# Interleaving of query, weight and max-unit pieces in the opening schedule of a hand-synchronised Perceiver kernel

A Trainium2 kernel in raw Bass, reviewed for correctness before it was run.

## The reference

~~~python
import numpy as np
import jax
import jax.numpy as jnp
def _softmax(x, axis=-1):
    return jax.nn.softmax(x, axis=axis)
def _gelu(x):
    return jax.nn.gelu(x, approximate=True)
def _silu(x):
    return jax.nn.silu(x)
def _sigmoid(x):
    return jax.nn.sigmoid(x)
def _layernorm(x, axis=-1, eps=1e-05):
    m = jnp.mean(x, axis=axis, keepdims=True)
    v = jnp.var(x, axis=axis, keepdims=True)
    return (x - m) / jnp.sqrt(v + eps)
def _scatter_add(tgt, idx, src, axis=0):
    return tgt.at[idx].add(src)
def _segment_sum(src, seg, n):
    return jax.ops.segment_sum(src, seg, n)
kernel_name = 'mk_perceiver_d1_seqx_r8_4116b9'
def setup_inputs(seed: int=0):
    np.random.seed(seed)
    _w = jnp.asarray
    def _rec_inputs():
        import jax
        import jax.numpy as jnp
        _rk = jax.random.key(seed)
        x = -0.000125 + 0.9999 * jax.random.normal(jax.random.fold_in(_rk, 1), (4, 128, 128), jnp.float32)
        _lenS = 128 - jax.random.randint(jax.random.fold_in(_rk, 7), (4,), 0, max(1, 128 // 4) + 1, jnp.int32)
        _lenS2 = 2048 - jax.random.randint(jax.random.fold_in(_rk, 8), (4,), 0, max(1, 2048 // 4) + 1, jnp.int32)
        _ctx_1024P = jax.random.normal(jax.random.fold_in(_rk, 11), (4, 16, 128), jnp.float32)
        _ctx_1024c = jax.random.dirichlet(jax.random.fold_in(_rk, 511), 0.3 * jnp.ones((16,), jnp.float32), (4, 2048))
        _ctx_1024t = jnp.einsum('bsk,bkd->bsd', _ctx_1024c, _ctx_1024P)
        _ctx_1024t = _ctx_1024t * jax.lax.rsqrt(jnp.mean(jnp.square(_ctx_1024t)) + 1e-12) * 0.953939
        ctx_1024 = -0.000514642 + 1.00011 * (_ctx_1024t + 0.3 * jax.random.normal(jax.random.fold_in(_rk, 611), (4, 2048, 128), jnp.float32))
        _validS = jnp.arange(128)[None, :] < _lenS[:, None]
        _validS2 = jnp.arange(2048)[None, :] < _lenS2[:, None]
        _causal = jnp.tril(jnp.ones((128, 128), dtype=bool))
        mask_BxS2_bf1 = jnp.ones((4, 2048), dtype=bool)
        return (x, ctx_1024, mask_BxS2_bf1)
    x, ctx_1024, mask_BxS2_bf1 = _rec_inputs()
    def _L0_xattn_setup():
        import jax, jax.numpy as jnp
        import numpy as np
        EPS = 1e-06
        NUM_HEADS = 16
        DIM_HEADS = 64
        def _ln(x, scale, bias):
            mu = jnp.mean(x, axis=-1, keepdims=True)
            var = jnp.mean(jnp.square(x - mu), axis=-1, keepdims=True)
            return (x - mu) * jax.lax.rsqrt(var + EPS) * scale + bias
        key = jax.random.key(seed)
        ks = jax.random.split(key, 8)
        b, n, m, dim, ctx_dim = (8, 512, 32, 128, 128)
        inner = NUM_HEADS * DIM_HEADS
        x = jax.random.normal(ks[0], (b, n, dim), dtype=jnp.float32)
        context = jax.random.normal(ks[1], (b, m, ctx_dim), dtype=jnp.float32)
        mask = jnp.ones((b, m), dtype=bool)
        Wq = jax.random.normal(ks[2], (dim, inner), dtype=jnp.float32) / np.sqrt(dim)
        Wkv = jax.random.normal(ks[3], (ctx_dim, 2 * inner), dtype=jnp.float32) / np.sqrt(ctx_dim)
        null_kv = jax.random.normal(ks[4], (2, DIM_HEADS), dtype=jnp.float32)
        Wo = jax.random.normal(ks[5], (inner, dim), dtype=jnp.float32) / np.sqrt(inner)
        return {'x': x, 'context': context, 'mask': mask, 'ln1_s': jnp.ones((dim,), jnp.float32), 'ln1_b': jnp.zeros((dim,), jnp.float32), 'lnc_s': jnp.ones((ctx_dim,), jnp.float32), 'lnc_b': jnp.zeros((ctx_dim,), jnp.float32), 'Wq': Wq, 'Wkv': Wkv, 'null_kv': null_kv, 'Wo': Wo, 'lno_s': jnp.ones((dim,), jnp.float32), 'lno_b': jnp.zeros((dim,), jnp.float32)}
    _L0_xattn_all = _L0_xattn_setup()
    _L0_xattn_in = {k: v for k, v in _L0_xattn_all.items() if k in ('ln1_s', 'ln1_b', 'lnc_s', 'lnc_b', 'Wq', 'Wkv', 'null_kv', 'Wo', 'lno_s', 'lno_b')}
    del _L0_xattn_all
    def _L0_attn_setup():
        import jax, jax.numpy as jnp
        import numpy as np
        D_MODEL = 128
        N_HEAD = 16
        D_HEAD = D_MODEL // N_HEAD
        N_CTX = 256
        ROPE_BASE = 10000.0
        SCALE = 1
        def _rope_cache(seq_len, d_head, dtype=jnp.float32):
            inv_freq = 1.0 / ROPE_BASE ** (jnp.arange(0, d_head, 2, dtype=jnp.float32) / d_head)
            t = jnp.arange(seq_len, dtype=jnp.float32)
            freqs = jnp.outer(t, inv_freq)
            emb = jnp.concatenate([freqs, freqs], -1)
            cos = jnp.cos(emb)[None, :, None, :].astype(dtype)
            sin = jnp.sin(emb)[None, :, None, :].astype(dtype)
            return (cos, sin)
        def _apply_rope(x, cos, sin):
            x_even = x[..., 0::2]
            x_odd = x[..., 1::2]
            x_rot = jnp.stack([-x_odd, x_even], axis=-1).reshape(x.shape)
            return x * cos + x_rot * sin
        def _rmsnorm(x, w):
            eps = jnp.finfo(x.dtype).eps
            var = jnp.mean(jnp.square(x), axis=-1, keepdims=True)
            return x * jax.lax.rsqrt(var + eps) * w
        key = jax.random.key(seed)
        ks = jax.random.split(key, 9)
        B, S = (2, N_CTX)
        x = jax.random.normal(ks[0], (B, S, D_MODEL), jnp.float32)
        s = 0.02
        Wq = jax.random.normal(ks[1], (D_MODEL, D_MODEL), jnp.float32) * s
        bq = jax.random.normal(ks[2], (D_MODEL,), jnp.float32) * s
        Wk = jax.random.normal(ks[3], (D_MODEL, D_MODEL), jnp.float32) * s
        bk = jax.random.normal(ks[4], (D_MODEL,), jnp.float32) * s
        Wv = jax.random.normal(ks[5], (D_MODEL, D_MODEL), jnp.float32) * s
        bv = jax.random.normal(ks[6], (D_MODEL,), jnp.float32) * s
        Wo = jax.random.normal(ks[7], (D_MODEL, D_MODEL), jnp.float32) * s
        norm_w = jnp.ones((D_HEAD,), jnp.float32)
        return {'x': x, 'Wq': Wq, 'bq': bq, 'Wk': Wk, 'bk': bk, 'Wv': Wv, 'bv': bv, 'Wo': Wo, 'norm_w': norm_w}
    _L0_attn_all = _L0_attn_setup()
    _L0_attn_in = {k: v for k, v in _L0_attn_all.items() if k in ('Wq', 'bq', 'Wk', 'bk', 'Wv', 'bv', 'Wo', 'norm_w')}
    del _L0_attn_all
    def _L0_ffn_setup():
        import jax, jax.numpy as jnp
        import numpy as np
        MICRO_BATCHES = 2
        TOP_K = 2
        LN_EPS = 1e-05
        B, S, D = (4, 512, 128)
        E = 8
        DFF = 4 * D
        def _layernorm(x, g, b):
            mu = jnp.mean(x, axis=-1, keepdims=True)
            var = jnp.mean(jnp.square(x - mu), axis=-1, keepdims=True)
            return (x - mu) * jax.lax.rsqrt(var + LN_EPS) * g + b
        key = jax.random.key(seed)
        ks = jax.random.split(key, 12)
        sd = 1.0 / np.sqrt(D)
        sf = 1.0 / np.sqrt(DFF)
        return {'x': jax.random.normal(ks[0], (B, S, D), dtype=jnp.float32), 'ln_g': jnp.ones((D,), jnp.float32), 'ln_b': jnp.zeros((D,), jnp.float32), 'attn_w': jax.random.normal(ks[1], (D, D), jnp.float32) * sd, 'attn_b': jnp.zeros((D,), jnp.float32), 'gate_w': jax.random.normal(ks[2], (D, E), jnp.float32) * sd, 'w1': jax.random.normal(ks[3], (E, D, DFF), jnp.float32) * sd, 'b1': jnp.zeros((E, DFF), jnp.float32), 'w2': jax.random.normal(ks[4], (E, DFF, D), jnp.float32) * sf, 'b2': jnp.zeros((E, D), jnp.float32), 'next_w': jax.random.normal(ks[5], (D, D), jnp.float32) * sd, 'next_b': jnp.zeros((D,), jnp.float32)}
    _L0_ffn_all = _L0_ffn_setup()
    _L0_ffn_in = {k: v for k, v in _L0_ffn_all.items() if k in ('ln_g', 'ln_b', 'attn_w', 'attn_b', 'gate_w', 'w1', 'b1', 'w2', 'b2', 'next_w', 'next_b')}
    del _L0_ffn_all
    return {'x': x, 'ctx_1024': ctx_1024, 'mask_BxS2_bf1': mask_BxS2_bf1, 'L0_xattn_ln1_s': _L0_xattn_in['ln1_s'], 'L0_xattn_ln1_b': _L0_xattn_in['ln1_b'], 'L0_xattn_lnc_s': _L0_xattn_in['lnc_s'], 'L0_xattn_lnc_b': _L0_xattn_in['lnc_b'], 'L0_xattn_Wq': _L0_xattn_in['Wq'], 'L0_xattn_Wkv': _L0_xattn_in['Wkv'], 'L0_xattn_null_kv': _L0_xattn_in['null_kv'], 'L0_xattn_Wo': _L0_xattn_in['Wo'], 'L0_xattn_lno_s': _L0_xattn_in['lno_s'], 'L0_xattn_lno_b': _L0_xattn_in['lno_b'], 'L0_attn_Wq': _L0_attn_in['Wq'], 'L0_attn_bq': _L0_attn_in['bq'], 'L0_attn_Wk': _L0_attn_in['Wk'], 'L0_attn_bk': _L0_attn_in['bk'], 'L0_attn_Wv': _L0_attn_in['Wv'], 'L0_attn_bv': _L0_attn_in['bv'], 'L0_attn_Wo': _L0_attn_in['Wo'], 'L0_attn_norm_w': _L0_attn_in['norm_w'], 'L0_ffn_ln_g': _L0_ffn_in['ln_g'], 'L0_ffn_ln_b': _L0_ffn_in['ln_b'], 'L0_ffn_attn_w': _L0_ffn_in['attn_w'], 'L0_ffn_attn_b': _L0_ffn_in['attn_b'], 'L0_ffn_gate_w': _L0_ffn_in['gate_w'], 'L0_ffn_w1': _L0_ffn_in['w1'], 'L0_ffn_b1': _L0_ffn_in['b1'], 'L0_ffn_w2': _L0_ffn_in['w2'], 'L0_ffn_b2': _L0_ffn_in['b2'], 'L0_ffn_next_w': _L0_ffn_in['next_w'], 'L0_ffn_next_b': _L0_ffn_in['next_b']}
def reference(x, ctx_1024, mask_BxS2_bf1, L0_xattn_ln1_s, L0_xattn_ln1_b, L0_xattn_lnc_s, L0_xattn_lnc_b, L0_xattn_Wq, L0_xattn_Wkv, L0_xattn_null_kv, L0_xattn_Wo, L0_xattn_lno_s, L0_xattn_lno_b, L0_attn_Wq, L0_attn_bq, L0_attn_Wk, L0_attn_bk, L0_attn_Wv, L0_attn_bv, L0_attn_Wo, L0_attn_norm_w, L0_ffn_ln_g, L0_ffn_ln_b, L0_ffn_attn_w, L0_ffn_attn_b, L0_ffn_gate_w, L0_ffn_w1, L0_ffn_b1, L0_ffn_w2, L0_ffn_b2, L0_ffn_next_w, L0_ffn_next_b):
    import jax
    import jax.numpy as jnp
    def _L0_xattn_ref(x, context, mask, ln1_s, ln1_b, lnc_s, lnc_b, Wq, Wkv, null_kv, Wo, lno_s, lno_b):
        import jax, jax.numpy as jnp
        import numpy as np
        EPS = 1e-06
        NUM_HEADS = 16
        DIM_HEADS = 64
        def _ln(x, scale, bias):
            mu = jnp.mean(x, axis=-1, keepdims=True)
            var = jnp.mean(jnp.square(x - mu), axis=-1, keepdims=True)
            return (x - mu) * jax.lax.rsqrt(var + EPS) * scale + bias
        b, n, _ = x.shape
        h, d = (NUM_HEADS, DIM_HEADS)
        scale = h ** (-0.5)
        xn = _ln(x, ln1_s, ln1_b)
        cn = _ln(context, lnc_s, lnc_b)
        q = xn @ Wq
        kv = cn @ Wkv
        k, v = jnp.split(kv, 2, axis=-1)
        def to_heads(t):
            return t.reshape(t.shape[0], t.shape[1], h, d).transpose(0, 2, 1, 3)
        q, k, v = (to_heads(q), to_heads(k), to_heads(v))
        nk = jnp.broadcast_to(null_kv[0], (b, h, 1, d))
        nv = jnp.broadcast_to(null_kv[1], (b, h, 1, d))
        k = jnp.concatenate((nk, k), axis=2)
        v = jnp.concatenate((nv, v), axis=2)
        sim = jnp.einsum('bhid,bhjd->bhij', q * scale, k)
        mfull = jnp.pad(mask, ((0, 0), (1, 0)), constant_values=True)[:, None, None, :]
        max_neg = -jnp.finfo(sim.dtype).max
        sim = jnp.where(mfull, sim, max_neg)
        attn = jax.nn.softmax(sim, axis=-1)
        out = jnp.einsum('bhij,bhjd->bhid', attn, v)
        out = out.transpose(0, 2, 1, 3).reshape(b, n, h * d)
        out = out @ Wo
        return _ln(out, lno_s, lno_b)
    def _L0_attn_ref(x, Wq, bq, Wk, bk, Wv, bv, Wo, norm_w):
        import jax, jax.numpy as jnp
        import numpy as np
        D_MODEL = 128
        N_HEAD = 16
        D_HEAD = D_MODEL // N_HEAD
        N_CTX = 256
        ROPE_BASE = 10000.0
        SCALE = 1
        def _rope_cache(seq_len, d_head, dtype=jnp.float32):
            inv_freq = 1.0 / ROPE_BASE ** (jnp.arange(0, d_head, 2, dtype=jnp.float32) / d_head)
            t = jnp.arange(seq_len, dtype=jnp.float32)
            freqs = jnp.outer(t, inv_freq)
            emb = jnp.concatenate([freqs, freqs], -1)
            cos = jnp.cos(emb)[None, :, None, :].astype(dtype)
            sin = jnp.sin(emb)[None, :, None, :].astype(dtype)
            return (cos, sin)
        def _apply_rope(x, cos, sin):
            x_even = x[..., 0::2]
            x_odd = x[..., 1::2]
            x_rot = jnp.stack([-x_odd, x_even], axis=-1).reshape(x.shape)
            return x * cos + x_rot * sin
        def _rmsnorm(x, w):
            eps = jnp.finfo(x.dtype).eps
            var = jnp.mean(jnp.square(x), axis=-1, keepdims=True)
            return x * jax.lax.rsqrt(var + eps) * w
        B, S, _ = x.shape
        split = lambda t: t.reshape(B, S, N_HEAD, D_HEAD)
        q = split(x @ Wq.T + bq)
        k = split(x @ Wk.T + bk)
        v = split(x @ Wv.T + bv)
        cos, sin = _rope_cache(S, D_HEAD, x.dtype)
        q = _apply_rope(_rmsnorm(q, norm_w), cos, sin)
        k = _apply_rope(_rmsnorm(k, norm_w), cos, sin)
        scores = jnp.einsum('bqhd,bkhd->bhqk', q, k)
        causal = jnp.tril(jnp.ones((S, S), x.dtype))
        pattern = jnp.square(scores / D_HEAD) * causal
        z = jnp.einsum('bhqk,bkhd->bqhd', pattern, v).reshape(B, S, D_MODEL)
        return x + z @ Wo.T * SCALE
    def _L0_ffn_ref(x, ln_g, ln_b, attn_w, attn_b, gate_w, w1, b1, w2, b2, next_w, next_b):
        import jax, jax.numpy as jnp
        import numpy as np
        MICRO_BATCHES = 2
        TOP_K = 2
        LN_EPS = 1e-05
        B, S, D = (4, 512, 128)
        E = 8
        DFF = 4 * D
        def _layernorm(x, g, b):
            mu = jnp.mean(x, axis=-1, keepdims=True)
            var = jnp.mean(jnp.square(x - mu), axis=-1, keepdims=True)
            return (x - mu) * jax.lax.rsqrt(var + LN_EPS) * g + b
        Bx, Sx, Dx = x.shape
        N = Bx * Sx
        x_flat = x.reshape(N, Dx)
        x_attn = _layernorm(x_flat, ln_g, ln_b) @ attn_w + attn_b + x_flat
        logits = x_attn @ gate_w
        _ = jax.lax.top_k(logits, TOP_K)
        tpe = N // (MICRO_BATCHES * E)
        g = x_attn.reshape(MICRO_BATCHES, E, tpe, Dx)
        h = jax.nn.gelu(jnp.einsum('metd,edf->metf', g, w1) + b1[None, :, None, :], approximate=False)
        y = jnp.einsum('metf,efd->metd', h, w2) + b2[None, :, None, :]
        out = jax.nn.gelu(y @ next_w + next_b, approximate=False)
        return out.reshape(Bx, Sx, Dx)
    x = x + _L0_xattn_ref(_layernorm(x, axis=-1), ctx_1024, mask_BxS2_bf1, L0_xattn_ln1_s, L0_xattn_ln1_b, L0_xattn_lnc_s, L0_xattn_lnc_b, L0_xattn_Wq, L0_xattn_Wkv, L0_xattn_null_kv, L0_xattn_Wo, L0_xattn_lno_s, L0_xattn_lno_b)
    x = x + _L0_attn_ref(_layernorm(x, axis=-1), L0_attn_Wq, L0_attn_bq, L0_attn_Wk, L0_attn_bk, L0_attn_Wv, L0_attn_bv, L0_attn_Wo, L0_attn_norm_w)
    x = x + _L0_ffn_ref(_layernorm(x, axis=-1), L0_ffn_ln_g, L0_ffn_ln_b, L0_ffn_attn_w, L0_ffn_attn_b, L0_ffn_gate_w, L0_ffn_w1, L0_ffn_b1, L0_ffn_w2, L0_ffn_b2, L0_ffn_next_w, L0_ffn_next_b)
    return x
_drawn_inputs = setup_inputs
def setup_inputs(seed=0):
    import zlib
    import numpy as np
    out = dict(_drawn_inputs(seed))
    spreads = {'L0_xattn_ln1_s': (1.0, 0.2),
     'L0_xattn_ln1_b': (0.0, 0.1),
     'L0_xattn_lnc_s': (1.0, 0.2),
     'L0_xattn_lnc_b': (0.0, 0.1),
     'L0_xattn_lno_s': (1.0, 0.2),
     'L0_xattn_lno_b': (0.0, 0.1),
     'L0_attn_norm_w': (1.0, 0.2),
     'L0_ffn_ln_g': (1.0, 0.2),
     'L0_ffn_ln_b': (0.0, 0.415),
     'L0_ffn_attn_b': (0.0, 0.45),
     'L0_ffn_b1': (0.0, 0.426),
     'L0_ffn_b2': (0.0, 0.305),
     'L0_ffn_next_b': (0.0, 0.28)}
    factors = {'L0_xattn_null_kv': 3.08, 'L0_attn_bq': 4.612, 'L0_attn_bk': 4.894}
    for name, (base, spread) in spreads.items():
        noise = np.random.default_rng([zlib.crc32(name.encode()), seed]).standard_normal(out[name].shape)
        drawn = base * np.exp(spread * noise) if base else spread * noise
        out[name] = jnp.asarray(drawn.astype(out[name].dtype))
    for name, factor in factors.items():
        out[name] = (out[name] * factor).astype(out[name].dtype)
    return out
~~~

## The kernel before

This version passed the check below.

Parts that the change does not touch are left out, as marked.

~~~python
from contextlib import ExitStack
import numpy as np
import concourse.bass as bass
from concourse import mybir
ALU = mybir.AluOpType
ACT = mybir.ActivationFunctionType
AX_X = mybir.AxisListType.X
F32 = mybir.dt.float32
F16 = mybir.dt.float16
U8 = mybir.dt.uint8
P = 128
B = 4
NCTX = 2048
JT = NCTX // P
NT = B * JT
H, DH = 16, 64
HT = H * DH // P
GH = 8
NG = B * H // GH
GW = GH * P
NHEADS = B * H
PAIRS = NG * JT // 2
AHEAD = 9
LATE = NHEADS - AHEAD
SHIFT = 60000.0
QSCALE = H ** -0.5
H2, D2 = 16, 8
E, FF = 8, 512
FT = FF // P
TE = 32
WSCALE = 64.0
W = B * P
(V_LN1S, V_LN1B, V_LNCS, V_LNCB, V_G, V_B, V_AB, V_NK, V_NV, V_B1) = range(10)
V_B2 = V_B1 + E * FT
NVEC = V_B2 + E
R_BQKV, R_NEXTB, R_LNOS, R_LNOB, R_NW = 0, 3 * P, 4 * P, 5 * P, 6 * P
NROW = R_NW + D2
M_AW, M_NEXT, M_ATTN = 0, 4, 5
def build(nc, x, ctx_in, mask, Wq, Wkv, Wo, w1, w2, vectors, spread, squares, rope, out):
    with ExitStack() as ctx:
        def sb(name, shape, dt=F32):
            return ctx.enter_context(nc.sbuf_tensor(name, shape, dt))
        sems = {}
        def S(name):
            if name not in sems:
                sems[name] = ctx.enter_context(nc.semaphore(name))
            return sems[name]
        cx = sb("cx", [P, NT, P])
        ch = sb("ch", [P, NT, P], F16)
        cl = sb("cl", [P, NT, P], F16)
        cTh = sb("cTh", [P, NT, P], F16)
        cTl = sb("cTl", [P, NT, P], F16)
        qh = sb("qh", [P, NHEADS * P], F16)
        ql = sb("ql", [P, NHEADS * P], F16)
        early = sb("early", [P, 6144])
        w2_sb = sb("w2_sb", [P, E, FT, P])
        p32 = sb("p32", [P, 2, GW])
        ph = sb("ph", [P, 2, GW], F16)
        pl = sb("pl", [P, 2, GW], F16)
        wvo = sb("wvo", [P, H, P + 1])
        wqT = p32[:, 0, :].rearrange("p (t n) -> p t n", t=HT)
        xn = p32[:, 1, 0:512].rearrange("p (b n) -> p b n", b=B)
        vrow = p32[0:NVEC, 1, 512:640]
        mrow = p32[0:NT, 1, 640:768]
        xnT = ph[:, :, :].rearrange("p s n -> p (s n)").bitcast(F32)[:, 0:W]
        aw_in = pl[:, :, :].rearrange("p s n -> p (s n)").bitcast(F32)[:, 0:4 * P].rearrange("p (k n) -> p k n", k=4)
        osum = cx[:, :, :].rearrange("p t d -> p (t d)")
        wkv = early[:, 0:2048]
        wq = early[:, 2048:3072]
        wo = early[:, 3072:4096].rearrange("p (t n) -> p t n", t=HT)
        wkT = early[:, 4096:5120].rearrange("p (t d) -> p t d", t=HT)
        wvT = early[:, 5120:6144].rearrange("p (t d) -> p t d", t=HT)
        absorb = early[:, 0:2048].rearrange("p (h d) -> p h d", h=H)
        wo_sum = w2_sb[:, 2]
        w1h = early[:, 0:2048].bitcast(F16).rearrange("p (e t n) -> p e t n", e=E, t=FT)
        w1l = early[:, 2048:4096].bitcast(F16).rearrange("p (e t n) -> p e t n", e=E, t=FT)
        w_stage = early[:, 4096:6144]
        w2f = w2_sb[:, :, :, :].rearrange("p e t n -> p (e t n)").bitcast(F16)
        w2h = w2f[:, 0:4096].rearrange("p (e t n) -> p e t n", e=E, t=FT)
        w2l = w2f[:, 4096:8192].rearrange("p (e t n) -> p e t n", e=E, t=FT)
        gp_sum = w2_sb[:, 0:2].rearrange("p a t n -> p (a t n)").rearrange("p (t n) -> p t n", t=JT)
        gp_sq = w2_sb[:, 4:8].rearrange("p a t n -> p (a t n)").rearrange("p (t n) -> p t n", t=JT)
        x_sb = sb("x_sb", [P, B, P])
        xb = x_sb
        col = sb("col", [P, NVEC])
        mrow8 = sb("mrow8", [NT, P], U8)
        mcol = sb("mcol", [P, NT])
        ident = sb("ident", [P, P])
        dmat = sb("dmat", [P, P])
        lmat = sb("lmat", [P, P])
        causal = sb("causal", [P, P])
        awT = sb("awT", [P, 4 * P])
        rowb = sb("rowb", [P, NROW])
        bqkv, nextb = rowb[:, R_BQKV:R_NEXTB], rowb[:, R_NEXTB:R_LNOS]
        lnos, lnob, nw = rowb[:, R_LNOS:R_LNOB], rowb[:, R_LNOB:R_NW], rowb[:, R_NW:NROW]
        late_w = sb("late_w", [P, 2, P])
        nextw, attnw = late_w[:, 0, :], late_w[:, 1, :]
        wm = sb("wm", [P, 3])
        rp = sb("rp", [P, 2 * D2])
        cosw = sb("cosw", [P, D2])
        sinw = sb("sinw", [P, D2])
        eps = sb("eps", [P, 5])
        qbias = sb("qbias", [P, 1])
        nullm = sb("nullm", [P, H])
        nk4 = sb("nk4", [P, 1])
        nvb = sb("nvb", [P, P])
        c0 = sb("c0", [P, P])
        stats = sb("stats", [P, JT, 6])
        stats2 = sb("stats2", [P, B, 6])
        mv = sb("mv", [P, JT, 2])
        mv2 = sb("mv2", [P, B, 2])
        sd = sb("sd", [P, JT])
        sd2 = sb("sd2", [P, B])
        rs = sb("rs", [P, JT])
        rs2 = sb("rs2", [P, B])
        sd3 = sb("sd3", [P, B])
        rs3 = sb("rs3", [P, B])
        rmask = sb("rmask", [P, JT])
        nmr = sb("nmr", [P, JT])
        gp_col = sb("gp_col", [P, 4, JT])
        mhalf = sb("mhalf", [P, JT])
        nneg = sb("nneg", [P, NHEADS])
        mx = sb("mx", [P, 2, 2])
        mt = sb("mt", [P, 1])
        mall = sb("mall", [P, NHEADS], F16)
        den = sb("den", [P, NHEADS])
        pnull = sb("pnull", [P, NHEADS])
        ps = ctx.enter_context(nc.psum_tensor("ps", [P, 8, 512], F32))
        psf = ps[:, :, :].rearrange("p a n -> p (a n)")
        SC = [psf[:, 0:GW], psf[:, GW:2 * GW]]
        OB = psf[:, 2 * GW:3 * GW]
        MB = psf[:, 3 * GW:4 * GW]
        arena = [t[:, :, :].rearrange("p t d -> p (t d)").bitcast(F32) for t in (ch, cl, cTh, cTl)]
        zs = [a_[:, 0:2048].rearrange("p (h n) -> p h n", h=H) for a_ in (arena[0], arena[2])]
        y3 = arena[0][:, 2048:2560].rearrange("p (b n) -> p b n", b=B)
        yh = arena[0][:, 2560:3072].rearrange("p (b n) -> p b n", b=B)
        x1 = arena[1][:, 0:512].rearrange("p (b n) -> p b n", b=B)
        u = arena[1][:, 512:1024].rearrange("p (b n) -> p b n", b=B)
        x1u = arena[1][:, 1024:1536].rearrange("p (b n) -> p b n", b=B)
        uT = arena[1][:, 1536:2048]
        ident16 = arena[1][:, 2048:2048 + P // 2].bitcast(F16)
        zT = arena[1][:, 2112:2624]
        y_part = arena[1][:, 2624:2752]
        rden = arena[1][:, 2816:2880]
        qk = arena[2][:, 2048:3072]
        vz = arena[3][:, 0:2048]
        cross = arena[3][:, 2048:2560]
        qk_sq = arena[3][:, 2560:3072]
        val = osum[:, 0:512]
        qk_r = osum[:, 512:1536]
        rms = osum[:, 1536:1664]
        lateh = ql[:, :].rearrange("p (a n) -> p a n", a=2)
        st = lateh[:, 0, :].rearrange("p (b s h c) -> p b s h c", b=B, s=2, h=H2)
        stT = lateh[:, 1, :].rearrange("p (b s g n) -> p b s g n", b=B, s=2, g=4)
        patt = qh[:, :].bitcast(F32).rearrange("p (s n) -> p s n", s=4)
        w3 = arena[1][:, 0:512].rearrange("p (b n) -> p b n", b=B)
        wh = arena[1][:, 512:1024].rearrange("p (b n) -> p b n", b=B)
        x2 = arena[1][:, 3072:3584].rearrange("p (b n) -> p b n", b=B)
        wnT = arena[1][:, 3584:4096]
        xaT = arena[0][:, 2048:2560]
        xah = arena[0][:, 2560:2816].bitcast(F16)
        xal = arena[0][:, 2816:3072].bitcast(F16)
        hgh = arena[2][:, 0:1024].bitcast(F16)
        hgl = arena[2][:, 1024:2048].bitcast(F16)
        hb = ql[:, :].bitcast(F32)[:, 0:2048]
        hg = ql[:, :].bitcast(F32)[:, 2048:4096]
        yT = arena[0][:, 0:512]
        fo = arena[0][:, 512:1024].rearrange("p (b n) -> p b n", b=B)
        fg = arena[0][:, 1024:1536].rearrange("p (b n) -> p b n", b=B)
        fin = arena[0][:, 1536:2048].rearrange("p (b n) -> p b n", b=B)
        ST_BANK = [4, 5, 5, 7]
        def by_parity(banks):
            return banks.rearrange("p (o j n) -> p o j n", o=2, n=P)
        def head_order(cols):
            return cols.rearrange("p (j o n) -> p o j n", o=2, n=P)
        UNITS = 2 * GH
        QP = H // 2
        pieces = [("Q", k) for k in range(QP)] + [("W", 0), ("W", 1), ("C", 0)]
        opening = pieces[0:2]
        for unit in range(UNITS):
            opening.append(("u", unit))
            if unit % 2 and unit // 2 + 2 < len(pieces):
                opening.append(pieces[unit // 2 + 2])
        opening += pieces[UNITS // 2 + 2:]
        def of_pair(flat, k):
            return flat.rearrange("p (b h n) -> p h b n", b=B, h=H)[:, 2 * k:2 * k + 2]
        def heads_first(banks):
            return banks.rearrange("p (h b n) -> p h b n", h=2, b=B)
        block = ctx.enter_context(nc.Block())
        T, V, A, G = nc.tensor, nc.vector, nc.scalar, nc.gpsimd
        @block.sync
        def _(sp):
            sp.dma_start(vrow, vectors).then_inc(S("vec_in"), 16)
            sp.dma_start(mrow8[:, :], mask.rearrange("b (t p) -> (b t) p", p=P)).then_inc(S("mask_in"), 16)
            sp.dma_start(cx[:, 0:JT // 2, :],
                         ctx_in[0, 0:NCTX // 2].rearrange("(t p) d -> p t d", p=P)).then_inc(S("ctx_in0"), 16)
            sp.dma_start(cx[:, JT // 2:JT, :],
                         ctx_in[0, NCTX // 2:].rearrange("(t p) d -> p t d", p=P)).then_inc(S("ctx_in0"), 16)
            sp.dma_start(aw_in, squares[M_AW:M_NEXT].rearrange("k p n -> p k n")).then_inc(S("aw_in"), 16)
            sp.dma_start(rowb[:, :], spread.partition_broadcast(P)).then_inc(S("row_in"), 16)
            for b in range(1, B):
                sp.dma_start(cx[:, b * JT:(b + 1) * JT, :],
                             ctx_in[b].rearrange("(t p) d -> p t d", p=P)).then_inc(S(f"ctx_in{b}"), 16)
            def rotate(b):
                for n, (dst, src) in enumerate(((cTh, ch), (cTl, cl))):
                    if b == 0:
                        sp.wait_ge(S("lo_split0" if n else "hi_split0"), 1)
                        if n == 0:
                            sp.wait_ge(S("hi_act"), 1)
                    if 2 * b + n:
                        sp.wait_ge(S("cT_ready"), 16 * (2 * b + n))
                    sp.dma_start_transpose(
                        dst[:, b * JT:(b + 1) * JT, :],
                        src[:, b * JT:(b + 1) * JT, :].rearrange("p t d -> p (t d)")).then_inc(S("cT_ready"), 16)
            rotate(0)
            sp.dma_start(late_w[:, :, :], squares[M_NEXT:M_ATTN + 1].rearrange("k p n -> p k n")).then_inc(S("late_in"), 16)
            sp.dma_start(rp[:, :], rope).then_inc(S("late_in"), 16)
            for b in range(1, B):
                sp.wait_ge(S("c_split"), b)
                rotate(b)
            sp.wait_ge(S("g_mm"), QP)
            sp.wait_ge(S("wvo_mm"), 2)
            sp.wait_ge(S("c0_mm"), 1)
            for k in range(4):
                if k:
                    sp.wait_ge(S("w_split"), k)
                if k < 2:
                    sp.dma_start(w_stage.rearrange("p (e f) -> p e f", e=4),
                                 w1[4 * k:4 * k + 4].rearrange("e d f -> d e f")).then_inc(S("w_in"), 16)
                else:
                    sp.dma_start(w_stage.rearrange("p (a n) -> p a n", n=P),
                                 w2[4 * k - 8:4 * k - 4].rearrange("e (t p) n -> p (e t) n", p=P)).then_inc(S("w_in"), 16)
            for g in range(NG - 1):
                sp.wait_ge(S("sums_ready"), g + 2)
                if g == 6:
                    sp.wait_ge(S("den_in"), 16 * 6 * GH)
                with sp.Fori(g * GH, (g + 1) * GH) as h:
                    sp.dma_start(den[:, bass.ds(h, 1)], osum[0:1, bass.ds(h * P, P)]).then_inc(S("den_in"), 16)
            o3 = out.rearrange("b t d -> t b d")
            sp.wait_ge(S("fin"), 1)
            sp.dma_start(o3, fin).then_inc(S("stored"), 16)
            sp.wait_ge(S("stored"), 16)
        @block.gpsimd
        def _(gp):
            n = [0]
            def step(ins):
                n[0] += 1
                ins.then_inc(S("gp_step"), 1)
                gp.wait_ge(S("gp_step"), n[0])
            step(G.memset(ident[:, :], 0.0))
            step(G.affine_select(out=ident[:, :], in_=ident[:, :], compare_op=ALU.not_equal, fill=1.0,
                                 base=0, pattern=[[-1, P]], channel_multiplier=1))
            step(G.tensor_copy(dmat[:, :], ident[:, :]))
            G.memset(dmat[0:1, 1:P], -1.0).then_inc(S("consts"), 1)
            step(G.memset(causal[:, :], 1.0))
            G.affine_select(out=causal[:, :], in_=causal[:, :], compare_op=ALU.is_ge, fill=0.0,
                            base=0, pattern=[[1, P]], channel_multiplier=-1).then_inc(S("causal"), 1)
            G.memset(wvo[:, :, P:P + 1], 0.0).then_inc(S("wvo_zero"), 1)
            gp.wait_ge(S("wvo_zero"), 1)
            G.memset(wvo[0:1, :, P:P + 1], 1.0).then_inc(S("wvo_pick"), 1)
            step(G.memset(mhalf[:, :], -0.5))
            gp.wait_ge(S("mask_col"), 1)
            gp.wait_ge(S("wo_in"), 16)
            step(G.tensor_tensor(wo_sum[:, :, :], wo[:, 0:4, :], wo[:, 4:8, :], ALU.add))
            step(G.tensor_tensor(wo_sum[:, 0:2, :], wo_sum[:, 0:2, :], wo_sum[:, 2:4, :], ALU.add))
            G.tensor_tensor(wo_sum[:, 0, :], wo_sum[:, 0, :], wo_sum[:, 1, :], ALU.add).then_inc(S("wo_summed"), 1)
            gp.wait_ge(S("hi_split0"), 1)
            gp.wait_ge(S("hi_act"), 1)
            x0 = cx[:, 0:JT, :]
            G.tensor_tensor(x0, x0, mv[:, :, 0:1].to_broadcast([P, JT, P]), ALU.subtract).then_inc(S("centred0"), 1)
            gp.wait_ge(S("centred0"), 1)
            G.tensor_tensor(x0, x0, rmask[:, :].unsqueeze(2).to_broadcast([P, JT, P]), ALU.mult).then_inc(S("centred0"), 1)
            for k in range(QP):
                gp.wait_ge(S("q32_ready"), k + 1)
                gp.wait_ge(S("qh_ready"), k + 1)
                for j in range(2):
                    last = G.tensor_tensor(of_pair(ql[:, :], k)[:, j], heads_first(p32[:, k % 2, :])[:, j],
                                           of_pair(qh[:, :], k)[:, j], ALU.subtract)
                last.then_inc(S("ql_ready"), 1)
            for b in range(1, B):
                def fold(t):
                    w = P // 4
                    while w >= 1:
                        step(G.tensor_tensor(t[:, :, 0:w], t[:, :, 0:w], t[:, :, w:2 * w], ALU.add))
                        w //= 2
                gp.wait_ge(S(f"ctx_in{b}"), 16)
                xt = cx[:, b * JT:(b + 1) * JT, :]
                cht = ch[:, b * JT:(b + 1) * JT, :]
                clt = cl[:, b * JT:(b + 1) * JT, :]
                mt_b = mcol[:, b * JT:(b + 1) * JT]
                step(G.tensor_tensor(gp_sum, xt[:, :, 0:DH], xt[:, :, DH:P], ALU.add))
                fold(gp_sum)
                negmu = gp_col[:, 0, :]
                step(G.tensor_scalar(negmu, gp_sum[:, :, 0], -1.0 / P, 0.0, op0=ALU.mult, op1=ALU.add))
                step(G.tensor_tensor(xt, xt, negmu.unsqueeze(2).to_broadcast([P, JT, P]), ALU.add))
                step(G.tensor_tensor(gp_sq, xt, xt, ALU.mult))
                step(G.tensor_tensor(gp_sum, gp_sq[:, :, 0:DH], gp_sq[:, :, DH:P], ALU.add))
                fold(gp_sum)
                step(G.tensor_scalar(gp_col[:, 1, :], gp_sum[:, :, 0], 1.0 / P, 1e-6, op0=ALU.mult, op1=ALU.add))
                step(G.tensor_tensor(gp_col[:, 2, :], gp_col[:, 1, :], mhalf[:, 0:JT], ALU.pow))
                step(G.tensor_tensor(gp_col[:, 3, :], gp_col[:, 2, :], mt_b, ALU.mult))
                step(G.tensor_tensor(xt, xt, gp_col[:, 3, :].unsqueeze(2).to_broadcast([P, JT, P]), ALU.mult))
                step(G.tensor_copy(cht, xt))
                step(G.tensor_tensor(clt, xt, cht, ALU.subtract))
                step(G.memset(clt[:, :, 0:1], 0.0))
                G.tensor_copy(cht[:, :, 0:1], mt_b.unsqueeze(2)).then_inc(S("c_split"), 1)
            gp.wait_ge(S("c_split"), B - 1)
            gp.wait_ge(S("g_mm"), QP)
            gp.wait_ge(S("wvo_mm"), 2)
            gp.wait_ge(S("c0_mm"), 1)
            for k in range(4):
                gp.wait_ge(S("w_in"), 16 * (k + 1))
                half = slice(4 * (k % 2), 4 * (k % 2) + 4)
                hi, lo = ((w1h, w1l) if k < 2 else (w2h, w2l))
                hi, lo = (w[:, half].rearrange("p e t n -> p (e t n)") for w in (hi, lo))
                step(G.tensor_scalar(w_stage, w_stage, WSCALE, 0.0, op0=ALU.mult, op1=ALU.add))
                step(G.tensor_copy(hi, w_stage))
                G.tensor_tensor(lo, w_stage, hi, ALU.subtract).then_inc(S("w_split"), 1)
            gp.wait_ge(S("sums_ready"), 7)
            G.memset(vz, 0.0).then_inc(S("vz_clear"), 1)
            G.memset(lateh[:, 0, :].bitcast(F32), 0.0).then_inc(S("st_clear"), 1)
            G.tensor_copy(ident16, ident[:, :]).then_inc(S("ident16"), 1)
            def sum_heads(n, b, heads, first):
                gp.wait_ge(S("zs_read"), n)
                w = heads // 2
                while w > 1:
                    step(G.tensor_tensor(zs[b % 2][:, first:first + w], zs[b % 2][:, first:first + w],
                                         zs[b % 2][:, first + w:first + 2 * w], ALU.add))
                    w //= 2
                step(G.tensor_tensor(y3[:, b, :], zs[b % 2][:, first], zs[b % 2][:, first + 1], ALU.add))
                G.tensor_tensor(y3[:, b, :], y3[:, b, :], c0[:, :], ALU.add).then_inc(S("y_gp"), 1)
            def rsqrt(name, s_, dst, src, scale, e, w):
                gp.wait_ge(S(name + "_var"), s_ + 1)
                step(G.tensor_scalar(dst, src, scale, e, op0=ALU.mult, op1=ALU.add))
                G.tensor_tensor(dst, dst, mhalf[:, 0:w], ALU.pow).then_inc(S(name + "_rs"), 1)
            def norm_rs(name, s_, e):
                rsqrt(name, s_, rs2[:, 2 * s_:2 * s_ + 2], mv2[:, 2 * s_:2 * s_ + 2, 1], 1.0, e, 2)
            def cross_part(s_):
                gp.wait_ge(S("rope_ready"), 1)
                gp.wait_ge(S("qkv_ready"), s_ + 1)
                c3 = cross.rearrange("p (m d) -> p m d", d=D2)
                q3 = qk[:, s_ * 512:(s_ + 1) * 512].rearrange("p (m d) -> p m d", d=D2)
                for k in range(2):
                    G.tensor_tensor(c3[:, :, k::2], q3[:, :, 1 - k::2],
                                    sinw[:, k::2].unsqueeze(1).to_broadcast([P, DH, 4]), ALU.mult).then_inc(S("cross"), 1)
            def causal_cut(hb_):
                gp.wait_ge(S("squared"), hb_ + 1)
                pv = patt[:, hb_ % 4, :].rearrange("p (h q) -> p h q", h=GH)
                G.affine_select(out=pv, in_=pv, compare_op=ALU.is_ge, fill=0.0, base=0,
                                pattern=[[0, GH], [1, P]], channel_multiplier=-1).then_inc(S("cut_gp"), 1)
            sum_heads(4, 0, H, 0)
            sum_heads(8, 1, H, 0)
            norm_rs("y", 0, 1e-6)
            norm_rs("x1", 0, 1e-5)
            sum_heads(12, 2, H, 0)
            sum_heads(14, 3, GH, 0)
            cross_part(0)
            norm_rs("y", 1, 1e-6)
            norm_rs("x1", 1, 1e-5)
            causal_cut(0)
            causal_cut(1)
            causal_cut(2)
            cross_part(1)
            causal_cut(3)
            causal_cut(5)
            causal_cut(7)
        @block.scalar
        def _(act):
            act.dma_start(x_sb[:, :, :], x.rearrange("b t d -> t b d")).then_inc(S("x_in"), 16)
            act.dma_start(wq, Wq).then_inc(S("wq_in"), 16)
            act.dma_start(wkv, Wkv).then_inc(S("wkv_in"), 16)
            act.dma_start(wo, Wo.rearrange("(t p) n -> p t n", p=P)).then_inc(S("wo_in"), 16)
            def root(name, dst, src, e, scale=1.0):
                act.wait_ge(S(name + "_var"), 1)
                A.activation(dst, src, ACT.Sqrt, bias=eps[:, e:e + 1], scale=scale).then_inc(S(name + "_sd"), 1)
            root("x", sd2[:, :], mv2[:, :, 1], 3, 1.0 + 1e-6)
            act.wait_ge(S("wqT_mm"), 1)
            A.activation(wqT, OB.rearrange("p (t n) -> p t n", t=HT), ACT.Copy).then_inc(S("wqT_ready"), 1)
            act.wait_ge(S("xnT_mm"), 1)
            A.activation(xnT, ps[:, 6, :], ACT.Identity, bias=col[:, V_LN1B:V_LN1B + 1],
                         scale=col[:, V_LN1S:V_LN1S + 1]).then_inc(S("xnT_ready"), 1)
            act.wait_ge(S("wkT_mm"), 1)
            A.activation(wkT.rearrange("p t d -> p (t d)"), SC[0], ACT.Copy, scale=QSCALE).then_inc(S("wkT_raw"), 1)
            root("c", sd[:, :], mv[:, :, 1], 1)
# ... lines 385 to 401 left out
            def row_to_slot(h):
                act.wait_ge(S("m_ready"), h + 1)
                if not (isinstance(h, int) and h == 0):
                    act.wait_ge(S("row_ready"), h * 16)
                act.dma_start(qh[0:1, bass.ds(h * P, P)], mall[:, bass.ds(h, 1)]).then_inc(S("row_ready"), 16)
            for what, k in opening:
                if what == "Q":
                    queries_hi(k)
# ... lines 410 to 413 left out
                elif what == "C":
                    act.wait_ge(S("c0_mm"), 1)
                    A.activation(c0[:, :], ps[:, 0, 0:P], ACT.Copy).then_inc(S("c0_ready"), 1)
                    A.activation(awT[:, :], ps[:, 1, :], ACT.Copy).then_inc(S("c0_ready"), 1)
                elif k % 2 and k >= 3:
                    row_to_slot(k // 2 - 1)
                    if k == UNITS - 1:
                        row_to_slot(GH - 1)
            def exps(s2, pr, with_row=False):
                act.wait_ge(S("qk"), pr * 2 + (s2 + 1))
                if not (isinstance(pr, int) and pr == 0):
                    act.wait_ge(S("pl_ready"), pr * 2 + (s2 - 1))
                A.activation(p32[:, s2, :], SC[s2], ACT.Exp).then_inc(S("p32_ready"), 1)
                if with_row:
                    row_to_slot(pr + (AHEAD - 1))
                if not (isinstance(pr, int) and pr == 0):
                    act.wait_ge(S("av"), pr * 2 + (s2 - 1))
                A.activation(ph[:, s2, :], SC[s2], ACT.Exp).then_inc(S("ph_ready"), 1)
# ... lines 432 to 507 left out
        def _(dve):
# ... lines 509 to 595 left out
            def head_max(h, m=0):
# ... lines 597 to 599 left out
                V.scalar_tensor_tensor(out=mall[:, bass.ds(h, 1)], in0=mt[:, :], scalar=SHIFT,
                                       in1=nneg[:, bass.ds(h, 1)], op0=ALU.add, op1=ALU.min).then_inc(S("m_ready"), 1)
            for k in range(UNITS):
                unit_max(k // 2, k % 2, [MB, OB][k % 2], k // 2 % 2)
                if k == 1:
# ... lines 605 to 607 left out
                    V.memset(cl[:, 0:JT, 0:1], 0.0).then_inc(S("lo_split0"), 1)
                if k % 2 == 0 and k:
                    head_max(k // 2 - 1, (k // 2 - 1) % 2)
            head_max(GH - 1, (GH - 1) % 2)
# ... lines 612 to 838 left out
        def _(pe):
# ... lines 840 to 906 left out
            def max_unit(h, half, dst):
# ... lines 908 to 910 left out
                last.then_inc(S("max_mm"), 1)
            for what, k in opening:
                if what == "Q":
                    queries(k)
# ... lines 915 to 930 left out
            def qk(s2, pr):
                first = isinstance(pr, int) and pr == 0
                if not first:
                    pe.wait_ge(S("ph_ready"), pr * 2 + (s2 - 1))
# ... lines 935 to 942 left out
            def av(s2, pr, start=False, stop=False):
# ... lines 944 to 947 left out
                for kk, (wt, pp) in enumerate(((ch, ph), (ch, pl), (cl, ph))):
                    for c in range(2):
                        last = mm(OB[:, c * 512:(c + 1) * 512],
                                  wt[:, :, :].rearrange("p t d -> p (t d)")[:, bass.ds(tile * P, P)],
                                  pp[:, s2, c * 512:(c + 1) * 512],
                                  start=start and kk == 0, stop=stop and kk == 2)
                last.then_inc(S("av"), 1)
            def head_unit(pr, half):
# ... lines 956 to 1122 left out
            for e in range(E):
                if e % 2 == 0:
                    pe.wait_ge(S("hgl_ready"), e // 2 + 1)
                for t in range(FT):
                    k = e * FT + t
                    for n, (wt, ht) in enumerate(((w2h, hgh), (w2h, hgl), (w2l, hgh))):
                        last = mm(ps[:, 7, e * 64:(e + 1) * 64], wt[:, e, t, :], ht[:, k * 64:(k + 1) * 64],
                                  start=t == 0 and n == 0, stop=t == FT - 1 and n == 2)
            last.then_inc(S("y_mm"), 1)
            pe.wait_ge(S("yT_ready"), 1)
# ... lines 1133 to 1137 left out
_X, _A, _F = "L0_xattn_", "L0_attn_", "L0_ffn_"
# ... lines 1139 to 1152 left out
def _rope_constants():
# ... lines 1154 to 1156 left out
    sign = np.tile(np.array([-1.0, 1.0], np.float32), D2 // 2)
    return np.concatenate([np.cos(emb), np.sin(emb) * sign], -1).astype(np.float32)
def kernel(**inputs):
# ... lines 1160 to 1163 left out
    for name, a in _layout(inputs).items():
        arrays[f"in_{name}"] = a
        args.append(nc.dram_tensor(f"in_{name}", a.shape, mybir.dt.from_np(a.dtype), kind="ExternalInput").ap())
    args.append(nc.dram_tensor("out_0", (B, P, P), F32, kind="ExternalOutput").ap())
# ... lines 1168 to 1171 left out
~~~

## The change

The opening list sets the order in which TensorE and ScalarE work through eight query pairs, two value-weight pieces, one constants piece and sixteen score-max units. The new version issues only one query pair before the first max unit and one more piece after every second unit, so the maxima of the first heads start sooner. Each query pair still comes before the units that read it, because unit `4k` is the first to need pair `k`. The remaining pieces follow after the last unit.

~~~diff
--- before.py
+++ after.py
@@ -175,14 +175,14 @@
             return cols.rearrange("p (j o n) -> p o j n", o=2, n=P)
         UNITS = 2 * GH
         QP = H // 2
         pieces = [("Q", k) for k in range(QP)] + [("W", 0), ("W", 1), ("C", 0)]
-        opening = pieces[0:2]
+        opening = pieces[0:1]
         for unit in range(UNITS):
             opening.append(("u", unit))
-            if unit % 2 and unit // 2 + 2 < len(pieces):
-                opening.append(pieces[unit // 2 + 2])
-        opening += pieces[UNITS // 2 + 2:]
+            if unit % 2:
+                opening.append(pieces[unit // 2 + 1])
+        opening += pieces[UNITS // 2 + 1:]
         def of_pair(flat, k):
             return flat.rearrange("p (b h n) -> p h b n", b=B, h=H)[:, 2 * k:2 * k + 2]
         def heads_first(banks):
             return banks.rearrange("p (h b n) -> p h b n", h=2, b=B)
~~~

## The check

The check is the build for the chip, then a run in the instruction-level simulator with its race detector on. The run must end, and the outputs must be finite and agree with the reference within bounds. The ways it can end:

A. it passes
B. a data race: two accesses to the same memory (SBUF, PSUM or DRAM) that nothing orders, a PSUM bank conflict among them
C. a semaphore race: a wait that different increments can meet, or an increment or clear that is not ordered with a wait and can change what the wait sees
D. deadlock or hang: instructions wait on each other for ever, whether the build finds the cycle, the simulator stops, or the run times out
E. NaN or inf turns up in an output or on the way
F. wrong values: finite, but they differ from the reference by more than the check allows
G. a read of memory that was never written or still holds another tile's data, or an access out of bounds
H. the build refuses the kernel: no space, an operand or instruction that the hardware rules do not allow, or a check of the builder such as low-precision accumulation
I. the chip stops the program with an error

## The review, before the run

**The two orders**
- `pieces` has 11 entries: Q0 to Q7, W0, W1, C0.
- Before: Q0 Q1 u0 u1 Q2 u2 u3 Q3 … u13 W0 u14 u15 W1 C0.
- After: Q0 u0 u1 Q1 u2 u3 Q2 u4 u5 Q3 … u13 Q7 u14 u15 W0 W1 C0.
- The last index inside the loop is 8, and the tail is `pieces[9:]`. Nothing is lost or doubled, so total increments are unchanged.

**Query before unit.** Unit k works on head k//2, which lies in pair k//4. Q1 is issued before u4, Q2 before u8 and Q3 before u12. The matmul order is sound. The PE wait on `qh_ready` in the unit branch is not shown. If it relied on Q3's reuse of a score bank, u4 would lose its cover; an explicit count is more likely.

**PSUM.** Units alternate `[MB, OB][k % 2]`, and the constants piece uses banks 0 and 1. The pieces keep their order among themselves, so the rotation through the score banks is unchanged. Safe as far as shown.

**Deadlock.**
- ScalarE's `row_to_slot(0)` at u3 waits for `m_ready` 1.
- VectorE issues `head_max(0)` at k = 2, after unit 2. PE reaches u2 after only Q0, u0, u1 and Q1.
- At u5, `row_to_slot(1)` needs u4, which follows Q2 on PE. ScalarE has handled Q2 by then.
- At u15, rows 6 and 7 need u14 and u15, both ahead of W0.
- No cycle appears, provided `hi_act` is issued before the opening loop and not inside a Q step.

**Row 0 of `qh`, the least trustworthy place.** Three accesses to these bytes matter here.
- ScalarE writes pair k (`qh_ready`).
- GpSimd reads all 128 partitions of pair k for `ql = p32 - qh` and signals `ql_ready`.
- `row_to_slot(h)` overwrites `qh[0:1, bass.ds(h * P, P)]` by DMA.

The overwrite must follow GpSimd's read. `row_to_slot` waits only on `m_ready` and `row_ready`, never on `ql_ready`.

The order can come only from ScalarE's earlier query steps. `p32[:, k % 2, :]` has two slots, so filling it for pair k should wait for `ql_ready` ≥ k − 1. This wait is in hidden lines, but the two slots force it.

Row h is issued at u(2h+3), except row 7, which goes with row 6 at u15, and needs `ql_ready` ≥ h//2 + 1:
- Before: the last query step was h + 2, which gives `ql_ready` ≥ h + 1. That is enough for every h.
- After: the last query step is h + 1, which gives only `ql_ready` ≥ h.
- h = 1 needs 1 and has 1; h = 2 needs 2 and has 2; h = 3 needs 2 and has 3.
- h = 0 needs 1 and has 0, because Q1 uses the fresh slot 1 and waits for no `ql`.

**Other routes that could order h = 0**
- `m_ready` 1 comes from VectorE, after units 0 to 2 and probably after `centred0`. GpSimd issues `centred0` before its `ql` loop, so that edge does not cover the read.
- `max_unit` has three hidden lines, enough for one hi-only product over two 512-column banks. It should need `qh`, not `ql`.
- The `ql` step sits on GpSimd behind two passes over `cx[:, 0:JT, :]`, so nothing makes it early by construction.

In time, GpSimd probably still reads first. Its 512-element subtract takes about 1.1 µs at the 2.6 cycles per element in the Trainium skill's "GPSIMD Engine Reference". VectorE must first do the low split of 2048 elements, then another max, and then the DMA must run. Finite and correct values are therefore likely, but luck of timing is not an order. A race detector should report the GpSimd read of `qh` against the ScalarE-queue DMA write.

**Other checks**
- Rows of different heads and later query writes touch disjoint columns.
- The w1 and w2 staging waits on `g_mm`, `wvo_mm` and `c0_mm` totals, which do not change.
- Numerics, shapes and dtypes are untouched, and nothing new is read before it is written.

Chances: A 0.23, B 0.62, C 0.02, D 0.07, E 0.01, F 0.03, G 0.01, H 0.01, I 0.00

Forecast: B

## The result

The version failed with a data race.

~~~text
RaceCondition: Single-core race (core 0)
WRITE(qh) without proper synchronization with prior op READ(qh) which is Pool instruction #20, but this WRITE is only synchronized with Pool instructions through #19. The current op is SDMA packets on HWDGE queue of Activation (qActDynamicHW) engines 0,1,2,3,4,5,6,7,8,9,10,11,12,13,14,15 (#4 on engine 0).
Prior Instruction I-264 :  PL TensorTensor wait:S[qh_ready]>=1 out=[dt.float16@ql_set:[[8192, 128], [2048, 4], [1, 128]]] in=[dt.float32@p32_set:[[2048, 128], [1, 512]], dt.float16@qh_set:[[8192, 128], [2048, 4], [1, 128]]] op=AluOpType.subtract 
Current Instruction I-587 : ACT DMACopy wait:S[m_ready]>=1 out=[dt.float16@qh_set:[[8192, 1], [1, 128], [1, 1]]] in=[dt.float16@mall_set:[[64, 128], [1, 1], [1, 1]]] queue=qActDynamicHW mode=Copy oob_is_err=True cce_op=AluOpType.bypass single_packet=False ant_dge_precooked=False  update:S[row_ready]+=16
~~~

## The repair

A later version passed the same check. Against the failing version:

~~~diff
--- before.py
+++ after.py
@@ -395,19 +395,21 @@
             def queries_hi(k):
                 act.wait_ge(S("g_mm"), k + 1)
                 A.activation(of_pair(qh[:, :], k), heads_first(SC[k % 2]), ACT.Identity,
                              bias=qbias[:, 0:1]).then_inc(S("qh_ready"), 1)
                 if k >= 2:
                     act.wait_ge(S("ql_ready"), k - 1)
                 A.activation(p32[:, k % 2, :], SC[k % 2], ACT.Identity, bias=qbias[:, 0:1]).then_inc(S("q32_ready"), 1)
             def row_to_slot(h):
                 act.wait_ge(S("m_ready"), h + 1)
-                if not (isinstance(h, int) and h == 0):
+                if isinstance(h, int) and h < GH:
+                    act.wait_ge(S("ql_ready"), h // 2 + 1)
+                else:
                     act.wait_ge(S("row_ready"), h * 16)
                 act.dma_start(qh[0:1, bass.ds(h * P, P)], mall[:, bass.ds(h, 1)]).then_inc(S("row_ready"), 16)
             for what, k in opening:
                 if what == "Q":
                     queries_hi(k)
                 elif what == "W":
                     act.wait_ge(S("wvo_mm"), k + 1)
                     A.activation(wvo[:, k * GH:(k + 1) * GH, 0:P].rearrange("p (j o) n -> p o j n", o=2),
                                  by_parity(SC[k]), ACT.Copy).then_inc(S("wvo_ready"), 1)
~~~

## Why

**The fault.** Moving the query pieces later removed the only wait that ordered one DMA after a GpSimd read.

Three steps matter for the first 128 columns of `qh`:
- ScalarE fills pair 0 in `queries_hi(0)` and signals `qh_ready`.
- GpSimd reads the pair to form `ql` and signals `ql_ready` after its second subtract.
- ScalarE's queue then overwrites partition 0 with `act.dma_start(qh[0:1, bass.ds(h * P, P)], mall[:, bass.ds(h, 1)])`.

In the failing version `row_to_slot(h)` waits on `m_ready`, and on `row_ready` only when `h` is not 0. Neither semaphore is raised by GpSimd's `ql` loop. The DMA was ordered after the read only because ScalarE's program order passed through an earlier `queries_hi(k)`. That function holds `if k >= 2: act.wait_ge(S("ql_ready"), k - 1)`, which protects the two slots of `p32`.

**Counting it out.** `row_to_slot(0)` is called at unit 3.
- Before the change, the order was Q0 Q1 u0 u1 Q2 u2 u3. `queries_hi(2)` waited for `ql_ready` ≥ 1, so GpSimd had finished pair 0.
- After the change, the order is Q0 u0 u1 Q1 u2 u3. `queries_hi(1)` has no `ql_ready` wait, because 1 is below 2. Row 0 is issued with nothing behind it.

The message fits. The write waits for `m_ready` ≥ 1, which is `h + 1` for `h` = 0. The read is a `subtract` with float16 `qh` as its second input, waiting for `qh_ready` ≥ 1, which is GpSimd's step for `k` = 0. Its access pattern of four blocks 2048 apart is one head over the four batches. The write is ordered only "through #19", and the read is #20.

Only row 0 lost its order. For `h` from 1 to 6 the last query step before the call is `h + 1`, so `ql_ready` ≥ `h` is assured, and the need is `h // 2 + 1`. That gives 1 against 1 for `h` = 1, 2 against 2 for `h` = 2, and a surplus beyond. Row 7, issued after Q7, has 6 assured against a need of 4.

**The repair.** The line that cures it is `act.wait_ge(S("ql_ready"), h // 2 + 1)`. For row 0 it demands `ql_ready` ≥ 1. That increment sits on the last subtract of pair 0, and the earlier subtract of the pair is in front of it on GpSimd. This is a real order between the reader and the overwriter. It also states the dependence where the overwrite happens, so it no longer leans on the schedule. For rows 1 to 7 the wait is already implied by the query steps of this order.

The new condition also drops the `row_ready` wait for rows 1 to 7. That wait ordered one row DMA after another and never covered GpSimd, so dropping it has nothing to do with this race. It does let several row DMAs share one semaphore while in flight. The Trainium skill's "DMA: Bandwidth & Descriptors" warns that an intermediate count does not then show which transfer has landed. The repaired version passed the check. Any waits of the readers on `row_ready` stand in lines left out.

The new schedule is kept: the repair does not touch `opening`.

**Not settled.** The message reports missing order. It does not show whether the DMA would land before the read on a chip, nor whether any output was wrong. Adding the `ql_ready` wait for `h` = 0 alone, with the old `row_ready` condition kept, would on this count be the smallest repair; not run.

## On a chip

It could do harm: if the DMA landed first, GpSimd would compute `ql` on partition 0 for head 0 of batch 0 from the max row in place of the query's high part. This rests on the code, which has no wait between the two. Nothing shown tells whether the DMA would ever win in time, or how far a wrong `ql` row would reach the output.

## The review in hindsight

The forecast and the cause were both right. The deciding step was to compare, row by row, the `ql_ready` count that ScalarE had already waited for with the count each overwrite needs. That ended in "h = 0 needs 1 and has 0, because Q1 uses the fresh slot 1 and waits for no `ql`".

The wait inside `queries_hi` was not visible to the review. It was inferred from the two slots of `p32[:, k % 2, :]`, and the repair's context lines print exactly that wait. The review then looked for other routes, through `m_ready`, `centred0` and the max units, before settling on a race. It also rightly refused to take GpSimd's likely lead in time as an order. The message names the same read and the same write. One count is loose without harm: in the old order the last query step before rows 6 and 7 was Q7, not `h + 2`, which still assures 6 against a need of 4. No real flaw shows in the steps that led to the forecast.

## What to carry to other kernels

When a schedule list is reordered in hand-synchronised code, check more than data flow and increment totals. For each overwrite, find the wait that puts it after the last read by each engine that reads those bytes, and ask whether that wait is its own or belongs to another step that happened to come earlier. Waits guarded by a test such as `if k >= 2` give nothing on the first trips, so count those trips separately. Put the wait next to the overwrite that needs it, as the repair does.
